# A change to a kernel

A Trainium2 kernel in raw Bass. Each change is traced through the code before it is run; then its result is given, and at the end why.

## The inputs

The reference program's inputs, by name, type and shape:

~~~text
L0_attn_query: float32 [1, 4096, 256]
L0_attn_Wq: float32 [256, 256]
L0_attn_bq: float32 [256]
L0_attn_Wk: float32 [256, 256]
L0_attn_bk: float32 [256]
L0_attn_Wv: float32 [256, 256]
L0_attn_bv: float32 [256]
L0_attn_Wo: float32 [256, 256]
L0_attn_bo: float32 [256]
L0_attn_gq: float32 [256]
L0_attn_betaq: float32 [256]
L0_attn_gk: float32 [256]
L0_attn_betak: float32 [256]
L0_attn_gv: float32 [256]
L0_attn_betav: float32 [256]
L0_attn_go: float32 [256]
L0_attn_betao: float32 [256]
L0_attn_scale: float32 []
L0_ffn_scale: float32 [256]
L0_ffn_centroids: float32 [8, 256]
L0_ffn_up_w: float32 [8, 256, 1024]
L0_ffn_down_w: float32 [8, 512, 256]
~~~

## The kernel

This version passes the check below. Parts that the changes do not touch are left out, as marked.

~~~python
from contextlib import ExitStack
import concourse.bass as bass
from concourse import mybir
ALU = mybir.AluOpType
ACT = mybir.ActivationFunctionType
AX = mybir.AxisListType
F32 = mybir.dt.float32
F32R = mybir.dt.float32r
BF16 = mybir.dt.bfloat16
I32 = mybir.dt.int32
U16 = mybir.dt.uint16
P = 128
N = 4096
D = 256
DC = D // P
NT = N // P
E = 8
HID = 512
HC = HID // P
ST = NT + E - 1
PAD = 16
CH = 4
CT = CH * P
NCH = NT // CH
YW = 3 * D + E
ROWA = 2 * D + 1
LN_EPS = 1e-5
RMS_EPS = 1e-6
G_, B_, BETA_, FS_, SCALE_ = 0, 8, 16, 24, 26
NV = 27
C_NEAR, C_TRI, C_PICK, C_SCAN, C_HEAD, C_SUM, C_END = 0, 384, 640, 896, 1024, 1152, 1280
def build(nc, x, wq, wk, wv, wo, vectors, centroids, up_w, down_w, consts, blocks, eye, out):
    with ExitStack() as ctx:
        sem = lambda name: ctx.enter_context(nc.semaphore(name))
        block_arena = [(nc.sbuf_base + 63) // 64 * 64]
        def place(name, shape, dt, at=None):
            size = 4 if dt in (F32, F32R, I32) else 2
            for n in shape[1:]:
                size *= n
            size = (size + 31) // 32 * 32
            if at is None:
                at = block_arena[0]
                block_arena[0] += size
            return nc.alloc_sbuf_tensor_at(name, shape, dt, offset=at), at
        up_sb, at_up = place("up_sb", [P, E, DC, 2 * HID], F32)
        down_sb, at_down = place("down_sb", [P, E, HC, D], F32)
        xs, _ = place("xs", [P, NT, D], F32, at=at_up)
        q_sp, _ = place("q_sp", [P, NT, D], BF16, at=at_up + 4 * NT * D)
        k_sp, _ = place("k_sp", [P, NT, D], BF16, at=at_up + 6 * NT * D)
        w_raw, _ = place("w_raw", [P, 4, DC, D], F32, at=at_down)
        diag, _ = place("diag", [P, 8, P], F32, at=at_down + 8192)
        w_cen, _ = place("w_cen", [P, DC, YW + D], F32, at=at_down + 12288)
        diag16, _ = place("diag16", [P, 3, 8, P], BF16, at=at_down + 20736)
        sgn_row, _ = place("sgn_row", [P, 4, D], F32, at=at_down + 26880)
        v_sp, at_v = place("v_sp", [P, PAD + NT + PAD, D], BF16)
        q_t, at_q = place("q_t", [P, DC, N], BF16)
        blk_tab, _ = place("blk_tab", [P, N], BF16)
        w_hi, at_w = place("w_hi", [P, DC, YW], F32R)
        w_lo, at_w2 = place("w_lo", [P, DC, YW], F32R)
        a_sp = [place(f"a_sp{k}", [P, DC, CT], F32R, at=at_w + 4096 * k)[0] for k in range(2)]
        s_out = [place(f"s_out{k}", [P, CH, D], BF16, at=at_w + 8192 + 2048 * k)[0] for k in range(2)]
        assert at_w2 + 4 * DC * YW - at_w >= 12288
        wo_hi, _ = place("wo_hi", [P, DC, D], F32R)
        wo_lo, _ = place("wo_lo", [P, DC, D], F32R)
        thr, _ = place("thr", [P, 4 * D], F32)
        fs_row, _ = place("fs_row", [P, D], F32)
        b_row, _ = place("b_row", [P, 4 * D], BF16)
        b_pick, _ = place("b_pick", [P, P], BF16)
        xn, at_xn = zip(*[place(f"xn{k}", [P, D + 2], F32) for k in range(4)])
        x_hi, at_xh = zip(*[place(f"x_hi{k}", [P, DC, P], F32R) for k in range(2)])
        x_lo, at_xl = zip(*[place(f"x_lo{k}", [P, DC, P], F32R) for k in range(2)])
        junk = [place(f"junk{k}", [P, D], BF16)[0] for k in range(4)]
        junk_v, _ = place("junk_v", [P, D], BF16)
        sq, at_sq = zip(*[place(f"sq{k}", [P, D], F32) for k in range(2)])
        cst, _ = place("cst", [P, C_END], BF16)
        ident, _ = place("ident", [P, P], F32)
        ident16, _ = place("ident16", [P, P], BF16)
        ones16, _ = place("ones16", [P, P], BF16)
        mean_w, _ = place("mean_w", [P, P], F32)
        ones32, _ = place("ones32", [P, P], F32)
        zeros16, _ = place("zeros16", [P, CT], BF16, at=at_q)
        vec_raw, _ = place("vec_raw", [NV, P], F32, at=at_q + 1024)
        vc, _ = place("vc", [P, NV], F32)
        cen_raw, _ = place("cen_raw", [E, D], F32, at=at_q + 2048)
        small, _ = place("small", [P, 128], F32)
        b16, _ = place("b16", [P, 24], BF16)
        eps4, _ = place("eps4", [P, 4, 4], F32)
        half_neg, _ = place("half_neg", [P, 4], F32)
        st6, _ = place("st6", [P, 2, 6], F32)
        mv2, _ = place("mv2", [P, 2, 2], F32)
        mv, _ = place("mv", [P, NT, 2], F32)
        pw, _ = place("pw", [P, 6, 4], F32)
        pv, _ = place("pv", [P, 4], F32)
        rstd, _ = place("rstd", [P, NT], F32)
        nmr, _ = place("nmr", [P, NT], F32)
        rms, _ = place("rms", [P, NT], F32)
        ss, _ = place("ss", [P, NT, 4], F32)
        rs, _ = place("rs", [P, NT, 4], F32)
        nx, _ = place("nx", [P, NT], F32)
        ny, _ = place("ny", [P, E], F32)
        dots, _ = place("dots", [P, NT, E], F32)
        ra, _ = place("ra", [P, NT, E], F32, at=at_xh[0])
        rb, _ = place("rb", [P, NT, E], F32, at=at_xh[1])
        hot, _ = place("hot", [P, NT, E], F32, at=at_xl[0])
        hot16, _ = place("hot16", [P, NT, E], BF16)
        eidx, _ = place("eidx", [P, E], F32)
        lev, _ = place("lev", [P, NT], F32)
        rt, _ = place("rt", [P, 4, NT], F32)
        r8, _ = place("r8", [P, 6, E], F32)
        pos, _ = place("pos", [P, NT], I32)
        ids, _ = place("ids", [P, NT], I32)
        tile_no, _ = place("tile_no", [P, ST], F32)
        tcmp, _ = place("tcmp", [1, ST, E], F32)
        tex, _ = place("tex", [1, ST], F32)
        expert, _ = place("expert", [1, ST], I32)
        none, _ = place("none", [ST, P], I32)
        slot_id, _ = place("slot_id", [P, ST], I32)
        from_id = [place(f"from_id{k}", [P, 1], I32)[0] for k in range(4)]
        to_id = [place(f"to_id{k}", [P, 1], I32)[0] for k in range(4)]
        from_n, to_n = sem("from_n"), sem("to_n")
        pool_passed, dve_passed = sem("pool_passed"), sem("dve_passed")
        sc16, _ = place("sc16", [P, D], BF16)
        sv_row, _ = place("sv_row", [P, D], F32, at=at_sq[0])
        m_f, _ = place("m_f", [P, D], F32, at=at_xl[1])
        m_hi, _ = place("m_hi", [P, D], BF16, at=at_sq[1])
        m_lo, _ = place("m_lo", [P, D], BF16, at=at_sq[1] + 2 * D)
        neg16, _ = place("neg16", [P, 2], BF16)
        thr2, _ = place("thr2", [P, 2], F32)
# ... lines 129 to 138 left out
        bank = [ctx.enter_context(nc.psum_tensor(f"bank{k}", [P, 512], F32)) for k in range(8)]
        rows_a = nc.dram_tensor("rows_a", (N, ROWA), F32, kind="Internal").ap()
        rows_s = nc.dram_tensor("rows_s", (N, D), BF16, kind="Internal").ap()
        slots = nc.dram_tensor("slots", (ST * P, 1), I32, kind="Internal").ap()
# ... lines 143 to 154 left out
        dve_n, pool_n = sem("dve_n"), sem("pool_n")
        group_n, aggr_done, norm_n, sq_done, out_n, fs_made, neg_made, rows_clear = sem("group_n"), sem("aggr_done"), sem("norm_n"), sem("sq_done"), sem("out_n"), sem("fs_made"), sem("neg_made"), sem("rows_clear")
        stats_done, rstd_done, xn_done, rms_put = sem("stats_done"), sem("rstd_done"), sem("xn_done"), sem("rms_put")
        xt_done, hi_done, lo_done = sem("xt_done"), sem("hi_done"), sem("lo_done")
        row_put = [sem(f"row_put{k}") for k in range(4)]
        qk_done, v_done, squared, qk_rs, v_rs = (sem("qk_done"), sem("v_done"), sem("squared"),
                                                     sem("qk_rs"), sem("v_rs"))
        spiked, dots_done, nx_done, st_n = sem("spiked"), sem("dots_done"), sem("nx_done"), sem("st_n")
        sums_done, qt_done, qt_kept = sem("sums_done"), sem("qt_done"), sem("qt_kept")
        hot_done, ranks_done, pos_done, none_put, id_put, ids_back = (
# ... lines 165 to 173 left out
        eht_done, eht_kept, down_done, z_done, g_done, sg_done, o_done = (
            sem("eht_done"), sem("eht_kept"), sem("down_done"), sem("z_done"), sem("g_done"), sem("sg_done"), sem("o_done"))
        def after(eng, s, count):
            if not isinstance(count, int) or count > 0:
                eng.wait_ge(s, count)
        def tile_of(buffer, t):
            return buffer[:, bass.ds(t, 1), :].rearrange("p a n -> p (a n)")
        def chain(eng, s):
            count = [0]
            def step(ins):
                count[0] += 1
                ins.then_inc(s, 1)
                eng.wait_ge(s, count[0])
            return step
        block = ctx.enter_context(nc.Block())
        @block.sync
        def _(sp):
# ... lines 191 to 197 left out
            sp.dma_start(blk_tab[:, :].bitcast(U16), blocks).then_inc(ld_b, 16)
            sp.dma_start(rows_a[:, D + 1:2 * D + 1], x).then_inc(x_copied, 16)
            sp.wait_ge(none_made, 1)
            sp.dma_start(slots.rearrange("(s p) a -> s (p a)", p=P), none[:, :]).then_inc(none_put, 16)
            sp.wait_ge(setup_done, 1)
            for e in range(0, E, 2):
                sp.dma_start(down_sb[:, e:e + 2, :, :],
                             down_w[e:e + 2].rearrange("e (c p) n -> p e c n", p=P)).then_inc(down_loaded, 16)
            sp.wait_ge(xn_done, NT)
            sp.wait_ge(stats_done, NT)
            sp.wait_ge(sums_done, NT)
# ... lines 209 to 215 left out
        def _(pe):
# ... lines 217 to 251 left out
            def transpose_x(k, i):
                t, s = k + 4 * i, k % 2
                pe.wait_ge(xn_done, t + 1)
                for c in range(DC):
                    last = pe.transpose(bank[s][:, c * P:(c + 1) * P], xn[k % 4][:, c * P:(c + 1) * P], ident[:, :])
                last.then_inc(xt_done, 1)
            def project(k, i):
                t, s = k + 4 * i, k % 2
                pe.wait_ge(lo_done, t + 1)
                after(pe, spiked, 3 * (t - 1))
                after(pe, dots_done, t - 1)
                for b, c0, c1, done in ((2 + s, 0, 2 * D, qk_done), (4 + s, 2 * D, YW, v_done)):
                    first = True
# ... lines 265 to 272 left out
            def accumulate(k, i):
                t = k + 4 * i
                pe.wait_ge(spiked, 3 * (t + 1))
                after(pe, qt_kept, t)
                for c in range(DC):
                    last = pe.transpose(bank[7][:, 64 * c:64 * c + 64].bitcast(BF16),
                                        tile_of(q_sp, t)[:, c * P:(c + 1) * P], ident16[:, :])
                last.then_inc(qt_done, 1)
                for c in range(DC):
                    pe.matmul(bank[6][:, c * P:(c + 1) * P], tile_of(k_sp, t)[:, c * P:(c + 1) * P],
                              tile_of(v_sp, t + PAD)[:, c * P:(c + 1) * P], start=False, stop=False,
                              skip_group_check=True)
                pe.matmul(bank[6][:, D:2 * D], pick[:, bass.ds(4 * t, P)], tile_of(v_sp, t + PAD),
                          start=False, stop=False, skip_group_check=True).then_inc(sums_done, 1)
            def step_a(k, i):
                if k < NT:
                    transpose_x(k, i)
                if 0 <= k - 1 < NT:
                    project(k - 1, i)
                if 0 <= k - 3 < NT:
                    accumulate(k - 3, i)
# ... lines 294 to 311 left out
            def attend(k, i):
                c = k + 2 * i
                pe.wait_ge(blk_ready, 16)
                for h in range(DC):
                    hs = slice(h * P, (h + 1) * P)
                    ps = bank[h]
                    after(pe, at_spiked, DC * (c - 1) + h + 1)
                    pe.matmul(ps[:, :], sc16[:, hs], blk_tab[:, bass.ds(c * CT, CT)], start=True, stop=False)
                    for part in (m_hi, m_lo):
                        pe.matmul(ps[:, :], part[:, hs], q_t[:, h, bass.ds(c * CT, CT)], start=False, stop=False)
                    for j in range(-1, CH + 1):
                        a, b = max(0, j - 1), min(CH, j + 2)
# ... lines 324 to 333 left out
            def project_out(k, i):
                c, s = k + 2 * i, k % 2
                pe.wait_ge(at_spiked, DC * (c + 1))
                for pair in range(2):
                    ps = bank[2 + 2 * s + pair]
                    after(pe, s_made, CH * (c - 2) + 2 * pair + 2)
                    for n in range(2):
                        tl = 2 * pair + n
# ... lines 342 to 362 left out
            def turn_rows(k, i):
                s = k + 4 * i
                pe.wait_ge(got[k % 4], 32 * (k // 4 + i + 1))
                after(pe, ext_kept, s)
                for c in range(DC):
                    last = pe.transpose(bank[4][:, c * P:(c + 1) * P], row_a[k % 4][:, c * P:(c + 1) * P], ident[:, :])
                last.then_inc(ext_done, 1)
            def turn_hidden(k, i):
                s = k + 4 * i
                pe.wait_ge(act_done, s + 1)
                after(pe, eht_kept, s)
                for c in range(HC):
                    last = pe.transpose(bank[5][:, c * P:(c + 1) * P], e_act[k % 2][:, c * P:(c + 1) * P], ident[:, :])
                last.then_inc(eht_done, 1)
            def expert_up(k, i):
                s = k + 4 * i
                e = pe.value_load(expert[0:1, bass.ds(s, 1)], min_val=0, max_val=E - 1)
                pe.wait_ge(ext_kept, s + 1)
                after(pe, act_done, s)
                w = up_sb[:, bass.ds(e, 1), :, :].rearrange("p a c n -> p (a c) n")
                for half in (1, 0):
                    for c in range(DC):
                        last = pe.matmul(bank[2 + half][:, :], e_xt[k % 2][:, c, :],
                                         w[:, c, half * HID:(half + 1) * HID], start=(c == 0), stop=(c == DC - 1))
                    last.then_inc(up_done, 1)
            def expert_down(k, i):
                s = k + 4 * i
                e = pe.value_load(expert[0:1, bass.ds(s, 1)], min_val=0, max_val=E - 1)
                pe.wait_ge(eht_kept, s + 1)
                after(pe, z_done, s - 1)
                w = down_sb[:, bass.ds(e, 1), :, :].rearrange("p a c n -> p (a c) n")
                for c in range(HC):
                    last = pe.matmul(bank[k % 2][:, 0:D], e_ht[k % 2][:, c, :], w[:, c, :],
                                     start=(c == 0), stop=(c == HC - 1))
                last.then_inc(down_done, 1)
            def step_c(k, i):
                if k < ST:
                    turn_rows(k, i)
                if 0 <= k - 2 < ST:
                    expert_down(k - 2, i)
                if 0 <= k - 1 < ST:
                    turn_hidden(k - 1, i)
                if k < ST:
                    expert_up(k, i)
            pe.wait_ge(pos_done, 2)
            pe.wait_ge(s_made, NT)
            pe.wait_ge(up_loaded, 16 * E)
            pe.wait_ge(down_loaded, 16 * E // 2)
            for k in range(4):
                step_c(k, 0)
            with pe.Fori(0, (ST - 4) // 4) as i:
                for k in range(4, 8):
                    step_c(k, i)
            for k in range(ST // 4 * 4, ST + 2):
                step_c(k, 0)
        @block.scalar
        def _(act):
            act.dma_start(cst[:, :].bitcast(U16), consts).then_inc(ld_c, 16)
            act.dma_start(ident[:, :], eye).then_inc(ld_c, 16)
            act.dma_start(vec_raw[:, :], vectors).then_inc(ld_c, 16)
            act.dma_start(cen_raw[:, :], centroids).then_inc(ld_c, 16)
            act.wait_ge(w_centred, 1)
            act.activation(w_hi[:, :, :], w_cen[:, :, 0:YW], ACT.Copy).then_inc(w_high, 1)
            act.activation(wo_hi[:, :, :], w_cen[:, :, YW:YW + D], ACT.Copy).then_inc(w_high, 1)
            def normalize(k, i):
                t = k + 4 * i
                act.wait_ge(rstd_done, k // 4 + i + 1)
                act.wait_ge(x_loaded, 16 * (k // 4 + i + 1))
                if k >= 4:
                    act.wait_ge(xt_done, t - 3)
                    act.wait_ge(nx_done, t - 3)
                    act.wait_ge(row_put[k % 4], 16 * (k // 4 + i))
                act.activation(xn[k % 4][:, 0:D], tile_of(xs, t), ACT.Identity, bias=nmr[:, bass.ds(t, 1)],
                               scale=rstd[:, bass.ds(t, 1)]).then_inc(xn_done, 1)
            def step_a(k, i):
                t, s = k + 4 * i, k % 2
                if k < NT:
                    act.wait_ge(xt_done, t + 1)
                    act.activation(x_hi[s][:, :, :], bank[s][:, 0:D].rearrange("p (c n) -> p c n", c=DC),
                                   ACT.Copy).then_inc(hi_done, 1)
                    act.wait_ge(xn_done, t + 1)
                    act.wait_ge(rms_put, t + 1)
                    act.dma_start(rows_a[bass.ds(t * P, P), 0:D + 1], xn[k % 4][:, 0:D + 1]).then_inc(row_put[k % 4], 16)
                if k + 1 < NT:
                    normalize(k + 1, i)
                if k >= 1:
                    u, su = t - 1, (k - 1) % 2
                    act.wait_ge(qk_done, u + 1)
                    for n in range(3):
                        if n == 2:
                            act.wait_ge(v_done, u + 1)
                        after(act, squared, 3 * (u - 1) + n + 1)
                        src = bank[2 + su][:, n * D:(n + 1) * D] if n < 2 else bank[4 + su][:, 0:D]
                        act.activation(junk[n][:, :], src, ACT.Square,
                                       accum_out=tile_of(ss, u)[:, n:n + 1]).then_inc(squared, 1)
            normalize(0, 0)
            for k in range(4):
                step_a(k, 0)
            with act.Fori(0, NT // 4 - 2) as i:
                for k in range(4, 8):
                    step_a(k, i)
            for k in range(NT - 4, NT + 1):
                step_a(k, 0)
            def squares_out(k, i):
                c, s = k + 2 * i, k % 2
                for pair in range(2):
                    act.wait_ge(wo_done, 2 * c + pair + 1)
                    for n in range(2):
                        m = 2 * pair + n
                        after(act, wo_sq, CH * (c - 1) + m + 1)
                        act.activation(junk[m][:, :], bank[2 + 2 * s + pair][:, n * D:(n + 1) * D], ACT.Square,
                                       accum_out=ss_out(c, m)).then_inc(wo_sq, 1)
            def put_s(k, i):
                c, s = k + 2 * i, k % 2
                act.wait_ge(s_made, CH * (c + 1))
                act.dma_start(rows_s[bass.ds(c * CT, CT), :].rearrange("(t p) n -> p t n", p=P),
                              s_out[s][:, :, :]).then_inc(s_put[s], 16)
            def ss_out(c, n):
                return ss[:, bass.ds(c * CH + n, 1), 3:4].rearrange("p a b -> p (a b)")
            squares_out(0, 0)
            for k in range(1, 3):
                squares_out(k, 0)
                put_s(k - 1, 0)
            with act.Fori(0, NCH // 2 - 2) as i:
                for k in range(3, 5):
                    squares_out(k, i)
                    put_s(k - 1, i)
            squares_out(NCH - 1, 0)
            put_s(NCH - 2, 0)
            put_s(NCH - 1, 0)
            def step_c(k, i):
                s, b = k + 4 * i, k % 2
                if k < ST:
                    act.wait_ge(ext_done, s + 1)
                    after(act, up_done, 2 * (s - 1))
                    for c in range(DC):
                        last = act.activation(e_xt[b][:, c, :], bank[4][:, c * P:(c + 1) * P], ACT.Copy,
                                              scale=vc[:, FS_ + c:FS_ + c + 1])
                    last.then_inc(ext_kept, 1)
                if k >= 2:
                    act.wait_ge(z_done, s - 1)
                    after(act, sg_done, s - 3)
                    act.activation(e_g[b][:, :], e_z[b][:, :], ACT.Silu).then_inc(g_done, 1)
                if k < ST:
                    act.wait_ge(up_done, 2 * s + 1)
                    after(act, act_done, s - 1)
                    act.activation(e_gate[b][:, :], bank[3][:, :], ACT.Silu,
                                   scale=row_a[k % 4][:, D:D + 1]).then_inc(gate_done, 1)
            for k in range(4):
# ... lines 512 to 518 left out
        def _(dve):
            V = nc.vector
# ... lines 521 to 527 left out
            def stats(k, i):
                t = k + 4 * i
                dve.wait_ge(x_loaded, 16 * (k // 4 + i + 1))
                V.bn_stats(st6[:, k % 2, :], tile_of(xs, t)).then_inc(st_n, 1)
                dve.wait_ge(st_n, t + 1)
                dve.sem_inc(dve_passed, 1)
                V.bn_aggr(mv2[:, k % 2, :], st6[:, k % 2, :]).then_inc(aggr_done, 1)
                dve.wait_ge(aggr_done, t + 1)
                V.tensor_copy(tile_of(mv, t), mv2[:, k % 2, :]).then_inc(stats_done, 1)
# ... lines 537 to 576 left out
                                                  small[:, 96 + 2 * p + c:97 + 2 * p + c], sgn_row[:, p, :],
                                                  ALU.subtract, ALU.mult)
            last.then_inc(w_centred, 1)
            dve.wait_ge(rows_made, 2)
            for h in range(2):
                V.tensor_copy(thr[:, 512 * h:512 * h + 512], bank[4 + h][:, :])
            V.tensor_tensor(diag[:, 0:2, :], eye8(ident, 2), spread(vc[:, FS_:FS_ + 2]), ALU.mult).then_inc(diag_made, 1)
            bm, bc = small[:, 104:108], small[:, 112:120]
            step(V.tensor_tensor(bm, small[:, 88:96:2], small[:, 89:96:2], ALU.add))
            step(V.tensor_tensor(bc.rearrange("p (a b) -> p a b", b=2),
                                 vc[:, B_:B_ + 8].rearrange("p (a b) -> p a b", b=2),
                                 bm.unsqueeze(2).broadcast_to([P, 4, 2]), ALU.subtract))
            step(V.tensor_tensor(bc, bc, sgn, ALU.mult))
            for part in range(3):
                step(V.tensor_copy(b16[:, 8 * part:8 * part + 8], bc))
                if part < 2:
                    step(V.tensor_tensor(bc, bc, b16[:, 8 * part:8 * part + 8], ALU.subtract))
            step(V.tensor_copy(ident16[:, :], ident[:, :]))
            for part in range(3):
                last = V.tensor_tensor(diag16[:, part, :, :], eye8(ident16, 8), spread(b16[:, 8 * part:8 * part + 8]),
                                       ALU.mult)
            last.then_inc(diag_made, 1)
            dve.wait_ge(rows_made, 3)
            V.tensor_copy(fs_row[:, :], bank[7][:, 0:D]).then_inc(fs_made, 1)
            step(V.tensor_copy(ny[:, :], bank[7][:, D:D + E]))
            dve.wait_ge(w_high, 2)
            V.tensor_tensor(w_lo[:, :, :], w_cen[:, :, 0:YW], w_hi[:, :, :].bitcast(F32), ALU.subtract)
            V.tensor_tensor(wo_lo[:, :, :], w_cen[:, :, YW:YW + D], wo_hi[:, :, :].bitcast(F32), ALU.subtract)
            dve.wait_ge(rows_made, 4)
            for h in range(2):
                last = V.tensor_copy(b_row[0:96, 512 * h:512 * h + 512], bank[4 + h][0:96, :])
            last.then_inc(setup_done, 1)
            V.memset(v_sp[:, 0:PAD, :], 0.0)
            step(V.memset(v_sp[:, PAD + NT:PAD + NT + PAD, :], 0.0))
            for k in range(8):
                stats(k, 0)
            def low_part(k, i):
                t, s = k + 4 * i, k % 2
                dve.wait_ge(hi_done, t + 1)
                V.tensor_tensor(x_lo[s][:, :, :], bank[s][:, 0:D].rearrange("p (c n) -> p c n", c=DC),
                                x_hi[s][:, :, :].bitcast(F32), ALU.subtract).then_inc(lo_done, 1)
            def spikes(k, i):
                t, s = k + 4 * i, k % 2
                dve.wait_ge(qk_rs, t + 1)
                r = tile_of(rs, t)
                V.scalar_tensor_tensor(tile_of(q_sp, t), bank[2 + s][:, 0:D], r[:, 0:1], thr[:, 0:D],
                                       ALU.mult, ALU.is_ge).then_inc(spiked, 1)
                V.scalar_tensor_tensor(tile_of(k_sp, t), bank[2 + s][:, D:2 * D], r[:, 1:2], thr[:, D:2 * D],
                                       ALU.mult, ALU.is_ge).then_inc(spiked, 1)
                dve.wait_ge(v_rs, t + 1)
                V.scalar_tensor_tensor(tile_of(v_sp, t + PAD), bank[4 + s][:, 0:D], r[:, 2:3], thr[:, 2 * D:3 * D],
                                       ALU.mult, ALU.is_ge).then_inc(spiked, 1)
                V.tensor_copy(tile_of(dots, t), bank[4 + s][:, D:D + E]).then_inc(dots_done, 1)
            def squared_norm(k, i):
                t = k + 4 * i
                dve.wait_ge(sq_done, t + 1)
                after(dve, nx_done, t)
                V.scalar_tensor_tensor(junk_v[:, :], sq[k % 2][:, :], 1.0, sq[k % 2][:, :], ALU.mult, ALU.mult,
                                       accum_out=nx[:, bass.ds(t, 1)]).then_inc(nx_done, 1)
            def keep_qt(k, i):
                t = k + 4 * i
                dve.wait_ge(qt_done, t + 1)
                V.tensor_copy(q_t[:, :, bass.ds(t * P, P)],
                              bank[7][:, 0:P].bitcast(BF16).rearrange("p (c n) -> p c n", c=DC)).then_inc(qt_kept, 1)
            def step_a(k, i, ahead):
                if k < NT:
                    low_part(k, i)
                if 0 <= k - 1 < NT:
                    spikes(k - 1, i)
                    squared_norm(k - 1, i)
                if 0 <= k - 3 < NT:
                    keep_qt(k - 3, i)
                if ahead:
                    stats(k + 8, i)
            for k in range(4):
                step_a(k, 0, True)
            with dve.Fori(0, NT // 4 - 3) as i:
                for k in range(4, 8):
                    step_a(k, i, True)
            for k in range(NT - 8, NT + 3):
                step_a(k, 0, False)
            dve.wait_ge(sums_done, NT)
            V.tensor_copy(sc16[:, :], bank[6][:, D:2 * D]).then_inc(m_done, 1)
            dve.wait_ge(sv_done, 1)
            step(V.tensor_copy(sv_row[:, :], bank[7][:, 0:D]))
            step(V.scalar_tensor_tensor(m_f[:, :], bank[6][:, 0:D], 2.0, sv_row[:, :], ALU.mult, ALU.subtract))
            step(V.tensor_tensor(m_f[:, :].rearrange("p (c n) -> p c n", c=DC),
                                 m_f[:, :].rearrange("p (c n) -> p c n", c=DC),
                                 head.unsqueeze(1).broadcast_to([P, DC, P]), ALU.mult))
            step(V.tensor_copy(m_hi[:, :], m_f[:, :]))
            V.tensor_tensor(m_lo[:, :], m_f[:, :], m_hi[:, :], ALU.subtract).then_inc(m_done, 1)
            scale = vc[:, SCALE_:SCALE_ + 1]
            dve.wait_ge(cvec_done, 1)
            step(V.tensor_scalar(thr2[:, :], bank[7][:, 0:DC], scale, 0.5, ALU.mult, ALU.mult))
            step(V.tensor_scalar(thr2[:, :], thr2[:, :], 0.5, None, ALU.add))
            over_e = lambda m: m.unsqueeze(2).broadcast_to([P, NT, E])
            over_t = lambda m: m.unsqueeze(1).broadcast_to([P, NT, E])
            A, B, HOT = ra[:, :, :], rb[:, :, :], hot[:, :, :]
            dve.wait_ge(nx_done, NT)
            dve.wait_ge(dots_done, NT)
            dve.wait_ge(tables_made, 4)
            step(V.tensor_tensor(A, dots[:, :, :], over_e(rms[:, :]), ALU.mult))
            step(V.tensor_tensor(rt[:, 0, :], nx[:, :], rms[:, :], ALU.mult))
            step(V.tensor_tensor(rt[:, 0, :], rt[:, 0, :], rms[:, :], ALU.mult))
            step(V.scalar_tensor_tensor(A, A, -2.0, over_t(ny[:, :]), ALU.mult, ALU.add))
            step(V.tensor_tensor(A, A, over_e(rt[:, 0, :]), ALU.add))
            step(V.tensor_reduce(rt[:, 1, :], A, AX.X, ALU.min))
            step(V.tensor_tensor(B, A, over_e(rt[:, 1, :]), ALU.is_equal))
            step(V.scalar_tensor_tensor(B, B, -float(E), over_t(eidx[:, :]), ALU.mult, ALU.add))
            step(V.tensor_reduce(rt[:, 1, :], B, AX.X, ALU.min))
            step(V.tensor_scalar(rt[:, 1, :], rt[:, 1, :], float(E), None, ALU.add))
            step(V.tensor_tensor(HOT, over_t(eidx[:, :]), over_e(rt[:, 1, :]), ALU.is_equal))
            V.tensor_copy(hot16[:, :, :], HOT).then_inc(hot_done, 1)
            dve.wait_ge(ranks_done, 1)
            step(V.tensor_copy(A, bank[6][:, NT * E:2 * NT * E].rearrange("p (t e) -> p t e", e=E)))
            for e in range(E):
                last = V.tensor_tensor_scan(rb[:, :, e], ones32[:, 0:NT], ra[:, :, e], 0.0, ALU.mult, ALU.add)
            step(last)
            step(V.tensor_tensor(A, B, A, ALU.subtract))
            step(V.tensor_copy(r8[:, 0, :], rb[:, NT - 1, :]))
            step(V.tensor_tensor(A, bank[6][:, 0:NT * E].rearrange("p (t e) -> p t e", e=E), A, ALU.add))
            by_e = rb[:, :, :].rearrange("p t e -> p (t e)").rearrange("p (e t) -> p e t", e=E)
            step(V.tensor_tensor(by_e, r8[:, 0, :].unsqueeze(2).broadcast_to([P, E, NT]),
                                 lev[:, :].unsqueeze(1).broadcast_to([P, E, NT]), ALU.is_gt))
            step(V.tensor_reduce(r8[:, 1, :], by_e, AX.X, ALU.add))
            step(V.tensor_tensor_scan(r8[:, 2, :], ones32[:, 0:E], r8[:, 1, :], 0.0, ALU.mult, ALU.add))
            step(V.tensor_tensor(r8[:, 3, :], r8[:, 2, :], r8[:, 1, :], ALU.subtract))
            step(V.tensor_scalar(r8[:, 3, :], r8[:, 3, :], float(P), None, ALU.mult))
            step(V.tensor_tensor(A, A, over_t(r8[:, 3, :]), ALU.add))
            step(V.tensor_tensor(A, A, HOT, ALU.mult))
            step(V.tensor_reduce(rt[:, 2, :], A, AX.X, ALU.add))
            V.tensor_copy(pos[:, :], rt[:, 2, :]).then_inc(pos_done, 1)
            step(V.tensor_tensor(tcmp[:, :, :], r8[0:1, 2, :].unsqueeze(1).broadcast_to([1, ST, E]),
                                 tile_no[0:1, :].unsqueeze(2).broadcast_to([1, ST, E]), ALU.is_le))
            step(V.tensor_reduce(tex[:, :], tcmp[:, :, :], AX.X, ALU.add))
            V.tensor_scalar(expert[:, :], tex[:, :], float(E - 1), None, ALU.min).then_inc(pos_done, 1)
            def attention_spikes(k, i):
                c, s = k + 2 * i, k % 2
                after(dve, wo_done, 2 * (c - 1))
                for h in range(DC):
                    dve.wait_ge(at_done, DC * c + h + 1)
                    V.tensor_scalar(a_sp[s][:, h, :], bank[h][:, :], scale, thr2[:, h:h + 1], ALU.mult,
                                    ALU.is_ge).then_inc(at_spiked, 1)
            def output_spikes(k, i):
                c, s = k + 2 * i, k % 2
                if k >= 2:
                    dve.wait_ge(s_put[s], 16 * (k // 2 + i))
                for pair in range(2):
                    dve.wait_ge(wo_rs, 2 * c + pair + 1)
                    for n in range(2):
                        tl = 2 * pair + n
                        V.scalar_tensor_tensor(s_out[s][:, tl, :], bank[2 + 2 * s + pair][:, n * D:(n + 1) * D],
                                               tile_of(rs, c * CH + tl)[:, 3:4], thr[:, 3 * D:4 * D],
                                               ALU.mult, ALU.is_ge).then_inc(s_made, 1)
# ... lines 731 to 739 left out
            def step_c(k, i):
                s, b = k + 4 * i, k % 2
                if 0 <= k - 2 < ST:
                    dve.wait_ge(down_done, s - 1)
                    after(dve, g_done, s - 3)
                    V.tensor_tensor(e_z[b][:, :], bank[b][:, 0:D], row_a[(k - 2) % 4][:, 0:D], ALU.add).then_inc(z_done, 1)
                if 0 <= k - 1 < ST:
                    dve.wait_ge(eht_done, s)
                    after(dve, down_done, s - 2)
                    V.tensor_copy(e_ht[1 - b][:, :, :], bank[5][:, :].rearrange("p (c n) -> p c n", c=HC)).then_inc(eht_kept, 1)
                if 0 <= k - 2 < ST:
# ... lines 751 to 757 left out
                if k < ST:
                    dve.wait_ge(gate_done, s + 1)
                    dve.wait_ge(up_done, 2 * s + 2)
                    after(dve, eht_done, s - 1)
                    V.scalar_tensor_tensor(e_act[b][:, :], bank[2][:, :], row_a[k % 4][:, D:D + 1], e_gate[b][:, :],
                                           ALU.mult, ALU.mult).then_inc(act_done, 1)
# ... lines 764 to 769 left out
                step_c(k, 0)
        @block.gpsimd
        def _(pool):
            G = nc.gpsimd
            step = chain(pool, pool_n)
            def held(s, count):
                after(pool, s, count)
                pool.sem_inc(pool_passed, 1)
            G.iota(none[:, :], [[0, P]], base=N, channel_multiplier=0).then_inc(none_made, 1)
            for n, val in enumerate((LN_EPS, RMS_EPS, D * LN_EPS, -1.0)):
                G.memset(eps4[:, n, :], val)
            step(G.memset(half_neg[:, :], -0.5))
            G.iota(ids[:, :], [[P, NT]], base=0, channel_multiplier=1).then_inc(tables_made, 1)
            G.iota(eidx[:, :], [[1, E]], base=E, channel_multiplier=0, allow_small_or_imprecise_dtypes=True).then_inc(tables_made, 1)
            G.iota(lev[:, :], [[P, NT]], base=0, channel_multiplier=0, allow_small_or_imprecise_dtypes=True).then_inc(tables_made, 1)
            G.iota(tile_no[:, :], [[1, ST]], base=0, channel_multiplier=0, allow_small_or_imprecise_dtypes=True).then_inc(tables_made, 1)
            pool.wait_ge(ld_c, 16 * 4)
            G.tensor_scalar(neg16[:, :], sum_rows[:, 0:2], -16.0, None, ALU.mult).then_inc(neg_made, 1)
            GROUP_STEPS = 6
            def group(g):
                def step(n, ins):
                    ins.then_inc(group_n, 1)
                    held(group_n, GROUP_STEPS * g + n)
                held(stats_done, 4 * (g + 1))
                m, v = (mv[:, bass.ds(4 * g, 4), n:n + 1].rearrange("p a b -> p (a b)") for n in range(2))
                into = lambda buffer: buffer[:, bass.ds(4 * g, 4)]
                t0, t1, t2, t3, t4, t5 = (pw[:, n, :] for n in range(6))
                step(1, G.tensor_tensor(t0, v, eps4[:, 0, :], ALU.add))
                step(2, G.tensor_tensor(t1, t0, half_neg[:, :], ALU.pow))
                G.tensor_copy(into(rstd), t1)
                step(3, G.tensor_tensor(t5, t1, m, ALU.mult))
                step(4, G.tensor_tensor(t2, t1, t1, ALU.mult))
                step(5, G.tensor_tensor(t3, t2, v, ALU.mult))
                step(6, G.tensor_tensor(t4, t3, eps4[:, 1, :], ALU.add))
                G.tensor_tensor(into(rms), t4, half_neg[:, :], ALU.pow)
                G.tensor_tensor(into(nmr), t5, eps4[:, 3, :], ALU.mult).then_inc(rstd_done, 1)
            def put_rms(k, i):
                t = k + 4 * i
                held(xn_done, t + 1)
                held(rstd_done, k // 4 + i + 1)
                G.tensor_copy(xn[k % 4][:, D:D + 1], rms[:, bass.ds(t, 1)]).then_inc(rms_put, 1)
            def norms(k, i):
                t = k + 4 * i
                for n, (a, b, ready) in enumerate(((0, 2, qk_rs), (2, 3, v_rs))):
                    held(squared, 3 * t + b)
                    G.tensor_tensor(pv[:, a:b], tile_of(ss, t)[:, a:b], eps4[:, 2, a:b], ALU.add).then_inc(norm_n, 1)
                    held(norm_n, 2 * t + n + 1)
                    G.tensor_tensor(tile_of(rs, t)[:, a:b], pv[:, a:b], half_neg[:, a:b], ALU.pow).then_inc(ready, 1)
            def scaled(k, i):
                t = k + 4 * i
                held(nx_done, t - 1)
                G.tensor_tensor(sq[k % 2][:, :], xn[k % 4][:, 0:D], fs_row[:, :], ALU.mult).then_inc(sq_done, 1)
            def step_a(k, i, ahead):
                if k < NT:
                    put_rms(k, i)
                if k >= 1:
                    norms(k - 1, i)
                if k < NT:
                    scaled(k, i)
                if ahead and k % 4 == 3:
                    group(k // 4 + i + 2)
            group(0)
            group(1)
            pool.wait_ge(fs_made, 1)
            for k in range(4):
                step_a(k, 0, True)
            with pool.Fori(0, NT // 4 - 3) as i:
                for k in range(4, 8):
                    step_a(k, i, True)
            for k in range(NT - 8, NT + 1):
                step_a(k, 0, False)
            def number(c0, c1):
                for t in range(c0, c1):
                    G.indirect_dma_start(slots, bass.IndirectOffsetOnAxis(ap=pos[:, t:t + 1], axis=0),
                                         ids[:, t:t + 1], None, bounds_check=ST * P - 1,
                                         oob_is_err=False).then_inc(id_put, 16)
            def norms_out(k, i):
                c = k + 2 * i
                for pair in range(2):
                    q = slice(2 * pair, 2 * pair + 2)
                    of = lambda buffer: buffer[:, bass.ds(c * CH + 2 * pair, 2), 3:4].rearrange("p a b -> p (a b)")
                    held(wo_sq, CH * c + 2 * pair + 2)
                    G.tensor_tensor(pv[:, q], of(ss), eps4[:, 2, q], ALU.add).then_inc(out_n, 1)
                    held(out_n, 2 * c + pair + 1)
                    G.tensor_tensor(of(rs), pv[:, q], half_neg[:, q], ALU.pow).then_inc(wo_rs, 1)
            for k in range(4):
                pool.wait_ge(row_put[k], 16 * NT // 4)
            pool.wait_ge(xt_done, NT)
            for k in range(4):
                G.memset(row_a[k][:, :], 0.0)
                last = G.memset(row_s[k][:, :], 0.0)
            last.then_inc(rows_clear, 1)
            pool.wait_ge(pos_done, 1)
            pool.wait_ge(none_put, 16)
            number(0, NT // 2)
            norms_out(0, 0)
            number(NT // 2, NT)
            with pool.Fori(0, (NCH - 2) // 2) as i:
                for k in range(1, 3):
                    norms_out(k, i)
            norms_out(NCH - 1, 0)
            def gather(k, i):
                s = k + 4 * i
                held(o_done, s - 3)
                G.tensor_copy(from_id[k % 4][:, :], slot_id[:, bass.ds(s, 1)]).then_inc(from_n, 1)
                held(from_n, s + 1)
                for rows, table in ((row_a, rows_a), (row_s, rows_s)):
                    G.indirect_dma_start(rows[k % 4][:, :], None, table,
                                         bass.IndirectOffsetOnAxis(ap=from_id[k % 4][:, :], axis=0),
                                         bounds_check=N - 1, oob_is_err=False).then_inc(got[k % 4], 16)
            def scatter(k, i):
                s = k + 4 * i
                if k >= 4:
                    held(sent[k % 4], 16 * (k // 4 + i))
                G.tensor_copy(to_id[k % 4][:, :], slot_id[:, bass.ds(s, 1)]).then_inc(to_n, 1)
                held(to_n, s + 1)
                held(o_done, s + 1)
                G.indirect_dma_start(out, bass.IndirectOffsetOnAxis(ap=to_id[k % 4][:, :], axis=0),
                                     e_o[k % 4][:, :], None, bounds_check=N - 1,
                                     oob_is_err=False).then_inc(sent[k % 4], 16)
# ... lines 890 to 910 left out
_NAMES = {"x": "L0_attn_query", "wq": "L0_attn_Wq", "wk": "L0_attn_Wk", "wv": "L0_attn_Wv", "wo": "L0_attn_Wo",
          "centroids": "L0_ffn_centroids", "up_w": "L0_ffn_up_w", "down_w": "L0_ffn_down_w"}
_VECTORS = ["L0_attn_gq", "L0_attn_gk", "L0_attn_gv", "L0_attn_go", "L0_attn_bq", "L0_attn_bk", "L0_attn_bv",
# ... lines 914 to 916 left out
    def bias(dist):
        n = dist + 1
        level = 12 - np.floor(np.log2(n)).astype(np.int64)
        return np.where(n >= N - 1, 0, level)
# ... lines 921 to 951 left out
    return bits(consts), bits(blocks.transpose(1, 0, 2, 3).reshape(P, N)), np.eye(P, dtype=np.float32)
def kernel(**inputs):
# ... lines 954 to 965 left out
    args = [nc.dram_tensor(f"in_{k}", arrays[k].shape, _mybir.dt.from_np(arrays[k].dtype), kind="ExternalInput").ap()
            for k in order]
    out = nc.dram_tensor("out_x", (N, D), F32, kind="ExternalOutput").ap()
# ... lines 969 to 972 left out
~~~

## The check

Each version is built for the chip and then run in the instruction-level simulator with its race detector on. The run must end, and the outputs must be finite and agree with the reference within bounds. A version can fail by a data race, a semaphore race, a deadlock, NaN or inf, wrong values, a read of memory that it has not written, or a refusal by the build. The simulator fills memory that was never written with NaN and refuses most reads of bytes that still belong to an earlier tile.

## Change 1, to the kernel above

~~~diff
--- before.py
+++ after.py
@@ -70,7 +70,6 @@
         x_hi, at_xh = zip(*[place(f"x_hi{k}", [P, DC, P], F32R) for k in range(2)])
         x_lo, at_xl = zip(*[place(f"x_lo{k}", [P, DC, P], F32R) for k in range(2)])
         junk = [place(f"junk{k}", [P, D], BF16)[0] for k in range(4)]
-        junk_v, _ = place("junk_v", [P, D], BF16)
         sq, at_sq = zip(*[place(f"sq{k}", [P, D], F32) for k in range(2)])
         cst, _ = place("cst", [P, C_END], BF16)
         ident, _ = place("ident", [P, P], F32)
@@ -440,9 +439,6 @@
                     act.wait_ge(xt_done, t + 1)
                     act.activation(x_hi[s][:, :, :], bank[s][:, 0:D].rearrange("p (c n) -> p c n", c=DC),
                                    ACT.Copy).then_inc(hi_done, 1)
-                    act.wait_ge(xn_done, t + 1)
-                    act.wait_ge(rms_put, t + 1)
-                    act.dma_start(rows_a[bass.ds(t * P, P), 0:D + 1], xn[k % 4][:, 0:D + 1]).then_inc(row_put[k % 4], 16)
                 if k + 1 < NT:
                     normalize(k + 1, i)
                 if k >= 1:
@@ -455,6 +451,13 @@
                         src = bank[2 + su][:, n * D:(n + 1) * D] if n < 2 else bank[4 + su][:, 0:D]
                         act.activation(junk[n][:, :], src, ACT.Square,
                                        accum_out=tile_of(ss, u)[:, n:n + 1]).then_inc(squared, 1)
+                    act.wait_ge(sq_done, u + 1)
+                    after(act, nx_done, u)
+                    act.activation(junk[3][:, :], sq[su][:, :], ACT.Square,
+                                   accum_out=nx[:, bass.ds(u, 1)]).then_inc(nx_done, 1)
+                    act.wait_ge(rms_put, u + 1)
+                    act.dma_start(rows_a[bass.ds(u * P, P), 0:D + 1],
+                                  xn[(k - 1) % 4][:, 0:D + 1]).then_inc(row_put[(k - 1) % 4], 16)
             normalize(0, 0)
             for k in range(4):
                 step_a(k, 0)
@@ -627,12 +630,6 @@
                 V.scalar_tensor_tensor(tile_of(v_sp, t + PAD), bank[4 + s][:, 0:D], r[:, 2:3], thr[:, 2 * D:3 * D],
                                        ALU.mult, ALU.is_ge).then_inc(spiked, 1)
                 V.tensor_copy(tile_of(dots, t), bank[4 + s][:, D:D + E]).then_inc(dots_done, 1)
-            def squared_norm(k, i):
-                t = k + 4 * i
-                dve.wait_ge(sq_done, t + 1)
-                after(dve, nx_done, t)
-                V.scalar_tensor_tensor(junk_v[:, :], sq[k % 2][:, :], 1.0, sq[k % 2][:, :], ALU.mult, ALU.mult,
-                                       accum_out=nx[:, bass.ds(t, 1)]).then_inc(nx_done, 1)
             def keep_qt(k, i):
                 t = k + 4 * i
                 dve.wait_ge(qt_done, t + 1)
@@ -643,7 +640,6 @@
                     low_part(k, i)
                 if 0 <= k - 1 < NT:
                     spikes(k - 1, i)
-                    squared_norm(k - 1, i)
                 if 0 <= k - 3 < NT:
                     keep_qt(k - 3, i)
                 if ahead:
@@ -820,11 +816,10 @@
                 held(nx_done, t - 1)
                 G.tensor_tensor(sq[k % 2][:, :], xn[k % 4][:, 0:D], fs_row[:, :], ALU.mult).then_inc(sq_done, 1)
             def step_a(k, i, ahead):
-                if k < NT:
-                    put_rms(k, i)
                 if k >= 1:
                     norms(k - 1, i)
                 if k < NT:
+                    put_rms(k, i)
                     scaled(k, i)
                 if ahead and k % 4 == 3:
                     group(k // 4 + i + 2)
~~~

### Trace

1. The diff in order.
 - `junk_v` is dropped: one [P, D] BF16 buffer, 512 bytes less.
 - ACT `step_a`: the `rows_a` put for tile t, with its waits on `xn_done` and `rms_put`, leaves the `k < NT` part.
 - ACT `step_a`, `k >= 1`: adds a Square of `sq[su]` into `junk[3]` with `accum_out` into `nx` column u, incrementing `nx_done`, then the put of tile u = t - 1.
 - DVE: `squared_norm` and its call are removed, along with its waits on `sq_done` and `nx_done`.
 - Pool `step_a`: `put_rms(k)` now follows `norms(k - 1)`.

2. Operands. `sq` is F32 in SBUF, `junk[3]` is BF16 [P, D] in SBUF, and `nx` column u is [P, 1] F32. The Trainium skill (ScalarE: Activation LUTs) lists Square and an accumulator output for ACTIVATE, so the instruction is legal. No printed line still uses `junk_v`. Space shrinks.

3. Row put. Does the DMA still see finished `xn`? `act.wait_ge(rms_put, u + 1)` needs Pool's copy for tile u, which follows `held(xn_done, t + 1)`. Both columns 0:D and column D are therefore complete. For k = 1, u = 0 and the slot is 0. For k = 5 with i = 2, u = 12, again slot 0. At the end k = 32 gives u = 31, slot 3. Each slot gets 8 puts, 128 increments, which matches Pool's `16 * NT // 4`. This closes.

4. Reuse of `xn`. `normalize(k + 1)` in step k = 7, i = 0 handles tile 8. It waits `xt_done` 5, `nx_done` 5 and `row_put[0]` 32. Tile 4's nx and put were issued in step 5, and by then `nx_done` will reach 6 (tiles 0 to 5, the last in step 6). Satisfied by earlier work, no cycle. `nx_done` 5 also proves that Pool's `scaled(4)` has read `xn[0]`, because the nx of tile 4 waits `sq_done` 5. Closed.

5. Cycle through Pool? Pool step k: `norms(k - 1)` needs `squared` up to 3k, given in ACT step k before the new waits. ACT step k then wants `sq_done` k and `rms_put` k, both from Pool step k - 1. That Pool step needs `xn_done` k (ACT step k - 2) and `nx_done` k - 2 (ACT step k - 2). First trips: k = 1 needs `sq_done` 1, Pool step 0, whose counts are zero or below. Last: k = 32 needs `sq_done` 32, Pool step 31, which needs `nx_done` 30 from ACT step 30. `group(2)` at Pool step 3 needs `stats_done` 12, DVE step 3, whose `spikes(2)` uses `norms(2)`, already done earlier in Pool step 3. No deadlock.

6. Overwrite of `sq` by Pool. `scaled(k)` holds `nx_done` at k - 1, meaning tiles 0 to k - 2 are read, and tile k - 2 is the last user of that slot. Closed by `held(nx_done, t - 1)`.

7. `junk[3]`. Within the phase `after(act, nx_done, u)` covers the previous write. `squares_out(0, 0)` writes `junk[3]` with a count of zero on `wo_sq`, but it first waits `wo_done`. PE's `project_out` waits `at_spiked`, and DVE reaches `attention_spikes` only after `dve.wait_ge(nx_done, NT)`. So nx of tile 31 is complete. Closed.

8. Aliases of `sq`, whose reader has moved from DVE to ACT. `sv_row` lies at `at_sq[0]`, `m_hi` at `at_sq[1]`, `m_lo` at `at_sq[1] + 2 * D`. All three are written by DVE. Formerly `squared_norm(31)` preceded those writes in DVE's own queue. Does any wait order ACT's read before them?
 DVE after its loop: `dve.wait_ge(sums_done, NT)`, copy `sc16`, `dve.wait_ge(sv_done, 1)`, write `sv_row`, two `m_f` steps, write `m_hi`, write `m_lo`. `dve.wait_ge(nx_done, NT)` stands only after these.

9. Slot 0, tile 30. ACT reads `sq[0]` in step 31, ahead of the three squares of tile 31 in step 32. `sums_done` 32 comes from `accumulate(31)`, which needs `spiked` 96, which needs `qk_rs` and `v_rs` 32, which need `squared` 96. The Trainium skill (PSUM page, Engine vs sequencer) calls the ScalarE queue strict FIFO, and the printed code relies on a last increment covering earlier ACT instructions (`ext_kept`). The read in step 31 is ahead of the increments of step 32, so `sv_row` is ordered to that extent.

10. Slot 1, tile 31. In ACT step 32 the order is: squares n = 0, 1, 2 (giving `squared` 96), then wait `sq_done` 32, wait `nx_done` 31, then the Square reading `sq[1]`. This read is after the instruction whose increment starts the chain. From `squared` 96 on, the chain is Pool `norms(31)`, DVE `spikes(31)`, PE `accumulate(31)`, DVE `sums_done`, and no link contains `nx_done` 32 or anything later on ACT. Pool's largest printed `nx_done` wait is 30, from `scaled(31)`.
 Could `sv_done` bring the order? It comes from PE lines left out. The buffers it would plausibly need concern spikes and sums, and no printed PE line waits on `nx_done` or `row_put`. On printed lines ACT's only increments after the nx read, before `squares_out`, are `nx_done` 32 and `row_put[3]`, and DVE waits for neither before `m_hi`.
 So ACT's read of `sq[1]` (1024 bytes) and DVE's writes of `m_hi` (first 512) and `m_lo` (last 512) are unordered. In time the read probably comes first, so the values may well be right, but nothing orders the pair.

11. Other removed DVE order. `m_f` at `at_xl[1]` and `ra`, `rb`, `hot` concern `x_hi`/`x_lo`, which the change does not touch. `nx` is read after `nx_done` NT. Pool's `put_rms` move leaves `rms` and `xn` column D guarded by `rstd_done` and `xn_done`. These close. The placement of `row_a` and `row_s` is left out, so nothing is claimed there.

12. Weighing. Deadlock, slot counts and legality close. The one fault is the tail of the phase: `m_hi`/`m_lo` over `sq[1]` against the ACT Square of tile 31, which a race detector should report on any schedule unless an unseen PE wait before `sv_done` covers it. A data race is the forecast.

Verdict before the run: it fails with a data race (chance of passing: 8 in 100).

### Result

The version failed with a data race.

~~~text
RaceCondition: Single-core race (core 0)
WRITE(m_hi_142) without proper synchronization with prior op READ(sq1_87) which is Activation instruction #229, but this WRITE is only synchronized with Activation instructions through #228.
Prior Instruction I-3645 : ACT Activation wait:S[nx_done]>=31 out=[dt.bfloat16@junk3_85_set:[[256, 128], [1, 256]], dt.float32@nx_112_set+31:[[32, 128], [1, 1]]] in=[dt.float32@sq1_87_set:[[256, 128], [1, 256]], 0, 1, 0] func=ActivationFunctionType.Square  update:S[nx_done]++1
Current Instruction I-4652 : DVE TensorCopy wait:S[dve_n]>=31 out=[dt.bfloat16@m_hi_142_set:[[256, 128], [1, 256]]] in=[dt.float32@m_f_141_set:[[256, 128], [1, 256]]]  update:S[dve_n]++1
~~~

## Trying a fix

Step 10 found this fault: DVE's I-4652 writes `m_hi` over `sq1` while ACT's I-3645, Square #229, is ordered only through #228. The repair brings `nx_done` 32 to DVE before the alias writes; moving its existing wait above `sv_row` covers all three.

~~~diff
--- before.py
+++ after.py
@@ -655,4 +655,5 @@
             V.tensor_copy(sc16[:, :], bank[6][:, D:2 * D]).then_inc(m_done, 1)
             dve.wait_ge(sv_done, 1)
+            dve.wait_ge(nx_done, NT)
             step(V.tensor_copy(sv_row[:, :], bank[7][:, 0:D]))
             step(V.scalar_tensor_tensor(m_f[:, :], bank[6][:, 0:D], 2.0, sv_row[:, :], ALU.mult, ALU.subtract))
@@ -669,5 +670,4 @@
             over_t = lambda m: m.unsqueeze(1).broadcast_to([P, NT, E])
             A, B, HOT = ra[:, :, :], rb[:, :, :], hot[:, :, :]
-            dve.wait_ge(nx_done, NT)
             dve.wait_ge(dots_done, NT)
             dve.wait_ge(tables_made, 4)
~~~

The last Square increments `nx_done` to 32 after reading `sq[1]`, so DVE now writes `sv_row`, `m_hi` and `m_lo` after every ACT read of `sq`. That Square needs `sq_done` 32 and `nx_done` 31, neither of which depends on DVE's tail, so no cycle arises. The later read of `nx` stays behind the moved wait. Buffers and counts stay the same. The remaining risk is a second race against a placement in left-out lines. Chance of passing: 88 in 100.

The patched version passed the check.

The run confirms that moving the wait ends the reported race and that no second fault or deadlock shows; the patched version was not run on a chip. The patch cures the fault and keeps the whole change. It orders slightly more than needed: `sv_row` and the `m_f` steps now also await tile 31's Square, so that overlap is given up. A wait directly before the `m_hi` copy would suffice by the printed lines.

## Why change 1 failed

The rule comes from the message: a WRITE must be synchronized with the prior READ. `m_hi` is placed `at=at_sq[1]`, so it shares bytes with `sq[1]`.

In the passing kernel `squared_norm(31)` read `sq[1]` on DVE itself, ahead of these writes, and DVE's own `step` waits on `dve_n`, for later DVE instructions, covered that read.

The Trainium skill's architecture page calls unsynced concurrent access to the same memory a real hazard. On a chip the short ACT read likely ends before the long chain does, but a late one would corrupt `nx` and could change routing (not run).

The trace in hindsight. The forecast of a data race was right, by the real cause; step 10 decided it.

One step is false in a detail. Step 5 says "Pool step 0, whose counts are zero or below": only the `nx_done` count is, at -1; `put_rms(0)` holds `xn_done` 1 and `rstd_done` 1. Both come from `normalize(0, 0)` and `group(0)`, so no deadlock follows.

Step 10 guessed at what `sv_done` waits for, on lines left out; the message's "only synchronized with Activation instructions through #228" settles that doubt. It also agrees with step 9, which held slot 0 ordered. The pair `m_lo` against the same read, also named in step 10, is likely unordered too; the patched version orders both.

To carry over. When a buffer's last reader moves to another engine, list every later tensor placed at the same address and check that its writer is ordered after the moved read, directly or through a chain of waits. An increment by the moved read, or by a later compute instruction on the same in-order engine, gives that order; one by an earlier instruction of that engine does not.
